# A change to a kernel

A Trainium2 kernel in raw Bass. Each change is traced through the code before it is run; then its result is given, and at the end why.

## The inputs

From the reference program:

~~~python
kernel_name = 'mk_xattn_ffn_d4_seqx_r8_e317d5'
~~~

The reference program's inputs, by name, type and shape:

~~~text
x: float32 [4, 256, 128]
ctx_2048: float32 [4, 256, 256]
mask_BxS2_fk1: float32 [4, 256]
mask_BxS2_if0: int32 [4, 256]
L0_xattn_W_src: float32 [256, 256]
L0_xattn_b_src: float32 [256]
L0_xattn_W_tgt: float32 [128, 128]
L0_xattn_b_tgt: float32 [128]
L0_xattn_W_out: float32 [128, 256]
L0_xattn_b_out: float32 [128]
L0_ffn_Wg: float32 [4, 128, 4]
L0_ffn_bg: float32 [4, 4]
L0_ffn_W1: float32 [4, 128, 512]
L0_ffn_b1: float32 [4, 512]
L0_ffn_W2: float32 [4, 512, 128]
L0_ffn_b2: float32 [4, 128]
L1_xattn_w_qkv: float32 [384, 128]
L1_xattn_w_proj: float32 [128, 128]
L1_xattn_b_proj: float32 [128]
L1_ffn_q_w: float32 [1024, 128]
L1_ffn_k_w: float32 [1024, 128]
L1_ffn_v_w: float32 [64, 128, 128]
L1_ffn_o_w: float32 [64, 128, 128]
L1_ffn_sel_v_w: float32 [64, 128]
L1_ffn_sel_o_w: float32 [64, 128]
L1_ffn_route_scale: float32 [1]
L2_xattn_W_in: float32 [128, 128]
L2_xattn_b_in: float32 [128]
L2_xattn_g_res: float32 [128]
L2_xattn_g_init: float32 [256]
L2_ffn_centroids: float32 [8, 128]
L2_ffn_ln_g: float32 [8, 128]
L2_ffn_ln_b: float32 [8, 128]
L2_ffn_w1: float32 [8, 512, 128]
L2_ffn_b1: float32 [8, 512]
L2_ffn_w2: float32 [8, 128, 512]
L2_ffn_b2: float32 [8, 128]
L3_xattn_Wq: float32 [128, 1024]
L3_xattn_Wkv: float32 [256, 2048]
L3_xattn_null_kv: float32 [2, 64]
L3_xattn_Wout: float32 [1024, 128]
L3_xattn_ln_scale: float32 [128]
L3_xattn_ln_bias: float32 [128]
L3_ffn_w_router: float32 [128, 32]
L3_ffn_w_gate: float32 [32, 128, 128]
L3_ffn_w_up: float32 [32, 128, 128]
L3_ffn_w_down: float32 [32, 128, 128]
~~~

## The kernel

This version passes the check below. Parts that the changes do not touch are left out, as marked.

~~~python
from contextlib import ExitStack
import numpy as np
import concourse.bass as bass
from concourse import mybir
F32 = mybir.dt.float32
BF16 = mybir.dt.bfloat16
I32 = mybir.dt.int32
ALU = mybir.AluOpType
ACT = mybir.ActivationFunctionType
AX = mybir.AxisListType
P = 128
B, S, D = 4, 256, 128
# ... lines 13 to 22 left out
        self.engine, self.semaphore, self.count = engine, semaphore, 0
# ... lines 24 to 32 left out
class Norm:
# ... lines 34 to 41 left out
    def statistics(self, dve, chain, n, src, eps, rms, h, places=None, twice=False):
# ... lines 43 to 45 left out
        tiles = range(h * NT // 2, (h + 1) * NT // 2)
        half = slice(tiles.start, tiles.stop)
        for t in tiles:
            ins = dve.bn_stats(k_stats[:, t, :], src[:, t, :])
        chain.then(ins)
        for t in tiles:
            ins = dve.bn_aggr(mean_var[:, t, :], k_stats[:, t, :])
        chain.then(ins)
        if rms:
            chain.then(dve.tensor_tensor(var_eps[:, half], mean_var[:, half, 0], mean_var[:, half, 0], ALU.mult))
            chain.then(dve.tensor_tensor(var_eps[:, half], var_eps[:, half], mean_var[:, half, 1], ALU.add))
            dve.tensor_scalar(var_eps[:, half], var_eps[:, half], eps, None, ALU.add).then_inc(self.var_ready, 1)
        elif twice:
            dve.tensor_scalar(var_eps[:, half], mean_var[:, half, 1], 1.0 + eps, eps * eps, ALU.mult, ALU.add)\
                .then_inc(self.var_ready, 1)
        else:
            dve.tensor_scalar(var_eps[:, half], mean_var[:, half, 1], eps, None, ALU.add).then_inc(self.var_ready, 1)
    def vector(self, dve, chain, n, src, dst, eps, rms=False, twice=False, between=None):
        k = self.k
        for h in range(2):
            self.statistics(dve, chain, n, src, eps, rms, h, twice=twice)
        if between:
            between(dve, chain)
        for t in range(NT):
            if t % (NT // 2) == 0:
                dve.wait_ge(self.rstd_ready, 2 * n + t // (NT // 2) + 1)
            if rms:
                ins = dve.tensor_scalar(dst[:, t, :], src[:, t, :], k.rstd[:, t:t + 1], None, ALU.mult)
            else:
                ins = dve.tensor_scalar(dst[:, t, :], src[:, t, :], k.mean_var[:, t, 0:1], k.rstd[:, t:t + 1],
                                        ALU.subtract, ALU.mult)
            ins.then_inc(self.ready, 1)
    def gpsimd(self, pool, n, places=None):
        k = self.k
        rstd, var_eps = (places["rstd"], places["var_eps"]) if places else (k.rstd[:, :], k.var_eps[:, :])
        for h in range(2):
            half = slice(h * NT // 2, (h + 1) * NT // 2)
# ... lines 83 to 95 stand in the diff
            act.wait_ge(self.turned, 2 * n + h + 1)
            act.activation(dst[:, h * HALF:(h + 1) * HALF], k.bank[banks[h]], ACT.Copy, scale=scale)\
                .then_inc(self.T_ready, 1)
def packed_attention(k, name, number, NH, HD, key_tiles, masked, eps, W, ahead=None):
    NHG = NH // 4
    R_MASK = 96
    R_MAX = R_MASK + (1 if masked else 0)
    ROWS = R_MAX + 3
    NK = key_tiles * P
    STEPS = NHG * key_tiles
    NG1 = TPB * NH * NK // HALF
    HPG = HALF // NK
    PER = NG1 // STEPS
    LAG = STEPS if masked else 2
    SHARES = 1 if masked else 2
    HPS = NH // SHARES
    scale = float(HD) ** -0.5
    assert PER * STEPS == NG1 and NH * HD == D and len(TERMS) * HD <= R_MASK
    k.carve_from(0)
    QS = [k.carve(BF16, NH, S) for _ in range(2)]
    KS = [k.carve(BF16, NH, NK) for _ in range(2)]
    VA = [k.carve(F32, key_tiles, NH, SLOT) for _ in range(2)]
    NM = k.carve(F32, B, NH, TPB)
    NMr = k.carve(F32, P)
    NMp = [k.carve(BF16, P) for _ in range(3)]
    vtmp = k.carve(F32, HALF)
    mark = k.carve_mark()
    q32, k32 = k.carve(F32, T), k.carve(F32, T)
    qp = [k.carve(BF16, T) for _ in range(3)]
    kp = [k.carve(BF16, T) for _ in range(3)]
    k.carve_back(mark)
    PT = [k.carve(F32, 4 * S) for _ in range(2)]
    OT = k.carve(F32, NHG, T)
    OTn = [k.carve(F32, NHG, P) for _ in range(2)]
    R = k.carve(F32, NT, NH)
    RX = [k.carve(F32, NH * SLOT) for _ in range(2)]
    if masked:
# ... lines 133 to 136 left out
    use = k.norm_use[number]
# ... lines 138 to 140 left out
    q_psum = count("q_psum", 2)
    k_psum = count("k_psum", 2)
    v_psum = count("v_psum", B)
    biased = count("biased", 4 if masked else 0)
    part = count("part", 8)
    rest = count("rest", 8)
    c_part = count("c_part", 2 if masked else 0)
    c_rest = count("c_rest", 2 if masked else 0)
    stored = count("stored", 16 * 12)
    c_stored = k.c_stored
    loaded = [[count(f"loaded{i}{j}", 2 * k.loads_of(name)) for j in range(SHARES)] for i in range(2)]
    v_sb = count("v_sb", B)
    p1_psum = count("p1_psum", B * NG1)
    p1_max = count("p1_max", B * NG1)
    nm_psum = count("nm_psum", B)
    nm_part = count("nm_part", 2 * B)
    nm_rest = count("nm_rest", 2 * B)
    nm_loaded = count("nm_loaded", 48 * B)
    p2_psum = count("p2_psum", B * STEPS)
    p2_exp = count("p2_exp", B * STEPS)
    av_done = count("av_done", B * STEPS)
    av_out = count("av_out", B * NHG)
    den_psum = count("den_psum", 1)
    den_ready = count("den_ready", 1)
    wide_ready = count("wide_ready", NT)
    bc_psum = count("bc_psum", NT)
    normed = count("normed", NT)
    out_psum = count("out_psum", NT)
    PIECES = [(what, h) for h in range(2) for what in ("k", "q")]
    def first_of(m):
        return 4 * (m // 2) + m % 2 + 1
    def last_of(m):
        return first_of(m) + 2
    def piece(m):
        what, h = PIECES[m]
        cols = slice(h * HALF, (h + 1) * HALF)
        return (k.bank[2 + h], k32, kp, cols) if what == "k" else (k.bank[h], q32, qp, cols)
    def tensor(pe):
# ... lines 179 to 185 stand in the diff
        for h in range(2):
            cols = slice(h * HALF, (h + 1) * HALF)
            if masked:
                for c in range(2):
                    ins = pe.matmul(bank[2 + h][:, :], W("k")[:, c, :], k.ctxT[:, c, cols], start=c == 0, stop=c == 1)
                ins.then_inc(k_psum.semaphore, 1)
        for h in range(2):
            cols = slice(h * HALF, (h + 1) * HALF)
            pe.wait_ge(k.norm.T_ready, 2 * use + h + 1)
            if not masked:
                pe.matmul(bank[2 + h][:, :], W("k"), k.xnT[:, cols], start=True, stop=True).then_inc(k_psum.semaphore, 1)
            pe.matmul(bank[h][:, :], W("q"), k.xnT[:, cols], start=True, stop=True).then_inc(q_psum.semaphore, 1)
        if masked:
            ahead.pe_counts(pe)
            ahead.pe_plugs(pe)
        def values(b):
            if b >= 1:
                pe.wait_ge(*v_sb.at(b))
                pe.wait_ge(*nm_rest.at(2 * b))
            for t in range(TPB):
                tt = b * TPB + t
                if masked:
                    for c in range(2):
                        ins = pe.matmul(bank[7][:, t * P:(t + 1) * P], k.ctxT[:, c, tt * P:(tt + 1) * P],
                                        W("v")[:, c, :], start=c == 0, stop=c == 1)
                else:
                    ins = pe.matmul(bank[7][:, t * P:(t + 1) * P], k.xnT[:, tt * P:(tt + 1) * P], W("v"),
                                    start=True, stop=True)
            ins.then_inc(v_psum.semaphore, 1)
        def first_pass(b, n):
            g = b * NG1 + n
            if g >= 2:
                pe.wait_ge(*p1_max.at(g - 1))
            t, h0 = n % TPB, n // TPB * HPG
            for j in range(HPG):
                ins = pe.matmul(bank[g % 2][:, j * NK:(j + 1) * NK],
                                QS[b % 2][0:R_MAX, h0 + j, t * P:(t + 1) * P],
                                KS[b % 2][0:R_MAX, h0 + j, :], start=True, stop=True)
            ins.then_inc(p1_psum.semaphore, 1)
        def second_pass(b, s):
            g = b * STEPS + s
            hg, kt = s // key_tiles, s % key_tiles
            if g >= 2:
                pe.wait_ge(*p2_exp.at(g - 1))
            for j in range(4):
                ins = pe.matmul(bank[2 + 2 * (g % 2) + j // 2][:, (j % 2) * S:(j % 2 + 1) * S],
                                KS[b % 2][0:ROWS, 4 * hg + j, kt * P:(kt + 1) * P],
                                QS[b % 2][0:ROWS, 4 * hg + j, :], start=True, stop=True)
            ins.then_inc(p2_psum.semaphore, 1)
        def denominators(b, hg):
            pe.wait_ge(*av_out.at(b * NHG + hg + 1))
            for t in range(b * TPB, (b + 1) * TPB):
                first = S + (t * NHG + hg) * 4
                ins = pe.matmul(bank[6][:, first:first + 4], OT[:, hg, t * P:(t + 1) * P], W("pick"),
                                start=True, stop=True)
            if b == B - 1 and hg == NHG - 1:
                ins.then_inc(den_psum.semaphore, 1)
        def weighted_values(b, s):
            g = b * STEPS + s
            hg, kt = s // key_tiles, s % key_tiles
            pe.wait_ge(*p2_exp.at(g + 1))
            if s == 0:
                pe.wait_ge(*v_sb.at(b + 1))
            if kt == 0 and g >= 1:
                denominators(*divmod(b * NHG + hg - 1, NHG))
            for j in range(4):
                ins = pe.matmul(bank[6][SLOT * j:SLOT * (j + 1), 0:S], VA[b % 2][:, kt, 4 * hg + j, :],
                                PT[g % 2][:, j * S:(j + 1) * S], start=kt == 0, stop=kt == key_tiles - 1,
                                tile_position=(0, SLOT * j))
            ins.then_inc(av_done.semaphore, 1)
        for b in range(B + 1):
# ... lines 257 to 262 stand in the diff
                        pe.wait_ge(*loaded[b % 2][u // (STEPS // SHARES)].at(k.loads_of(name) * (b // 2 + 1)))
                    for i in range(PER):
                        first_pass(b, PER * u + i)
                if u == LAG - 1 and b < B:
                    values(b)
                if u >= LAG and b > 0:
                    s = u - LAG
                    if s == 0:
                        pe.wait_ge(*nm_loaded.at(48 * b))
                        if masked and b == 1:
                            pe.wait_ge(ahead.z_ready, 2)
                    second_pass(b - 1, s)
                    if s > 0:
                        weighted_values(b - 1, s - 1)
                if u == STEPS and b < B:
                    pe.wait_ge(*p1_max.at(NG1 * (b + 1)))
                    pe.wait_ge(*v_sb.at(b + 1))
                    pe.transpose(bank[7][0:TPB * NH, 0:P], NM[:, b, :, :].rearrange("p h t -> p (h t)"),
                                 k.ident[:, :]).then_inc(nm_psum.semaphore, 1)
                    if masked and b == 0:
                        ahead.pe_sums(pe)
            if b > 0:
                weighted_values(b - 1, STEPS - 1)
        denominators(B - 1, NHG - 1)
        def spread(t):
            pe.wait_ge(*wide_ready.at(t + 1))
            if t >= 3:
                pe.wait_ge(*normed.at(t - 2))
            for hg in range(NHG):
                ins = pe.matmul(bank[1 + t % 3][:, hg * P:(hg + 1) * P], RX[t % 2][:, hg * P:(hg + 1) * P],
                                k.ident[:, :], start=True, stop=True)
            ins.then_inc(bc_psum.semaphore, 1)
        def project(t):
            pe.wait_ge(*normed.at(t + 1))
            if t >= 4:
                pe.wait_ge(k.x_tiles, NT * number + t - 3)
            dst = bank[4 + t % 4][:, 0:P]
            if masked:
                pe.matmul(dst, k.xnT[:, t * P:(t + 1) * P], W("ox"), start=True, stop=False)
            for hg in range(NHG):
                ins = pe.matmul(dst, OTn[t % 2][:, hg, :], W("o")[:, hg, :], start=hg == 0 and not masked,
# ... lines 304 to 310 left out
    def scalar(act):
        k.norm.scalar(act, use, k.xnT)
        for pair in range(2):
            for m in (2 * pair, 2 * pair + 1):
                src, f32, parts, cols = piece(m)
                if masked:
                    act.wait_ge(*biased.at(m + 1))
                    src = f32[:, cols]
                else:
                    act.wait_ge(*(k_psum, q_psum)[m % 2].at(PIECES[m][1] + 1))
                act.activation(parts[0][:, cols], src, ACT.Copy).then_inc(part.semaphore, 1)
            for m in (2 * pair, 2 * pair + 1):
                src, f32, parts, cols = piece(m)
                act.wait_ge(*rest.at(first_of(m)))
                act.activation(parts[1][:, cols], f32[:, cols], ACT.Copy).then_inc(part.semaphore, 1)
        if masked:
# ... lines 327 to 355 left out
    def gpsimd(pool):
        if not masked:
# ... lines 358 to 362 left out
        def fill_queries(i):
            chained(pool.memset(QS[i][:, :, :], 0.0))
            if masked:
                chained(pool.memset(QS[i][R_MASK:R_MASK + 1, :, :], 1.0))
        if masked:
            ahead.pool_consts(pool)
            fill_queries(0)
            k.norm.gpsimd(pool, use)
# ... lines 371 to 374 left out
        else:
# ... lines 376 to 378 left out
            k.norm.gpsimd(pool, use)
# ... lines 380 to 386 left out
    def sync(sp):
# ... lines 388 to 411 left out
        def load(b, share):
# ... lines 413 to 427 left out
            if masked:
# ... lines 429 to 432 left out
        if not masked:
# ... lines 434 to 443 left out
        if masked:
# ... lines 445 to 447 left out
        for b in range(B):
# ... lines 449 to 461 left out
            if masked and b == B - 2:
                k.load_later(sp, ("l0f",))
        if masked:
            k.load_later(sp, ("l1x", "l1f", "l1v", "l2f_small"))
    def vector(dve, chain):
# ... lines 467 to 469 left out
        k.norm.vector(dve, chain, use, k.x, k.xn, eps, between=between if masked else None)
        bank = k.bank
        if masked:
            ahead.dve_hits(dve, chain)
        dve.wait_ge(k.weights[name], 16)
        if masked:
            dve.wait_ge(k.mask_ready, 1)
            for m in range(4):
                src, f32, parts, cols = piece(m)
                dve.wait_ge(*(k_psum, q_psum)[m % 2].at(PIECES[m][1] + 1))
                dve.scalar_tensor_tensor(out=f32[:, cols], in0=src, scalar=W(("bk", "bq")[m % 2]),
                                         in1=k.mask_bc[:, cols], op0=ALU.add, op1=ALU.mult).then_inc(biased.semaphore, 1)
        for pair in range(2):
            for m in (2 * pair, 2 * pair + 1):
                src, f32, parts, cols = piece(m)
                dve.wait_ge(*part.at(first_of(m)))
                dve.tensor_tensor(f32[:, cols], f32[:, cols] if masked else src, parts[0][:, cols], ALU.subtract)\
                    .then_inc(rest.semaphore, 1)
            for m in (2 * pair, 2 * pair + 1):
                src, f32, parts, cols = piece(m)
# ... lines 490 to 492 left out
            if masked and pair == 0:
                ahead.dve_bounds(dve)
        if masked:
# ... lines 496 to 501 left out
        def values(b):
# ... lines 503 to 506 left out
            src = bank[7][:, 0:TPB * P].rearrange("p (t h d) -> p t h d", t=TPB, h=NH)
            if masked:
# ... lines 509 to 531 left out
        for b in range(B + 1):
            for u in range(STEPS + LAG):
# ... lines 534 to 536 left out
                if u == LAG - 1 and b < B:
                    values(b)
                    if masked and b == 0:
# ... lines 540 to 547 left out
                if u == STEPS + 1 and b < B:
# ... lines 549 to 553 left out
                    if masked and b == 0:
# ... lines 555 to 584 left out
def dense_experts(k, name, number, E, W, routing):
# ... lines 586 to 593 left out
    xl = None if routing else k.carve(F32, NT, D)
# ... lines 595 to 599 left out
    use = k.norm_use[number]
# ... lines 601 to 611 left out
    up_psum = count("up_psum", FT * ITEMS * ROUNDS)
    h_ready = count("h_ready", FT * ITEMS * ROUNDS)
    down_psum = count("down_psum", ITEMS * ROUNDS)
    combined = count("combined", ITEMS * ROUNDS)
    hT_ready = count("hT_ready", 0 if routing else E)
    acc = k.xn
    def x_for(pe, e, half):
        cols = slice(half * HALF, (half + 1) * HALF)
        return k.xnT[:, cols] if routing else hT[e % 2][:, cols]
    def tensor(pe):
        bank = k.bank
        pe.wait_ge(k.weights[name], 16 if routing else 32)
        def up(r, i):
            g = r * ITEMS + i
            e, half = i // 2, i % 2
            if not routing and half == 0:
                pe.wait_ge(*hT_ready.at(e + 1))
            for f in range(FT):
                if g >= 1:
                    pe.wait_ge(*h_ready.at(FT * (g - 1) + f + 1))
                pe.matmul(bank[f], W("w1")[:, e, f * P:(f + 1) * P], x_for(pe, e, half), start=True, stop=True)\
                    .then_inc(up_psum.semaphore, 1)
        def down(r, i):
            g = r * ITEMS + i
            pe.wait_ge(*h_ready.at(FT * (g + 1)))
            if g >= 2:
                pe.wait_ge(*combined.at(g - 1))
            for t in range(TPH):
                for f in range(FT):
                    ins = pe.matmul(bank[4 + g % 2][:, t * P:(t + 1) * P], H[g % 2][:, f, t * P:(t + 1) * P],
                                    W("w2")[:, i // 2, f, :], start=f == 0, stop=f == FT - 1)
            ins.then_inc(down_psum.semaphore, 1)
        def turn(r, h):
            for t in range(h * TPH, (h + 1) * TPH):
                pe.wait_ge(*combined.at(r * ITEMS - 1 + h))
                ins = pe.transpose(bank[6 + h][:, (t % TPH) * P:(t % TPH + 1) * P], k.xn[:, t, :], k.ident[:, :])
            ins.then_inc(turned.semaphore, 1)
        for r in range(ROUNDS):
# ... lines 650 to 656 stand in the diff
            else:
                turn(r, 0)
                pe.wait_ge(*T_ready.at(2 * r - 1))
                up(r, 0)
                turn(r, 1)
                pe.wait_ge(*T_ready.at(2 * r))
            for t in range(NT):
                ins = pe.matmul(bank[6][:, t * E:(t + 1) * E], k.xnT[:, t * P:(t + 1) * P], W("router")[:, r, :],
                                start=True, stop=True)
            ins.then_inc(logits_psum.semaphore, 1)
            if not routing:
                up(r, 0)
            up(r, 1)
            down(r, 0)
            pe.wait_ge(*cw_ready.at(r + 1))
            for t in range(NT):
                ins = pe.transpose(bank[6 + t // TPH][0:E, (t % TPH) * P:(t % TPH + 1) * P], cw[:, t, :],
                                   k.ident[:, :])
                if t % TPH == TPH - 1:
                    ins.then_inc(cwT_psum.semaphore, 1)
            up(r, 2)
            down(r, 1)
            for t in range(NT):
                pe.wait_ge(*cwT_sb.at(2 * r + t // TPH + 1))
                ins = pe.matmul(bank[6 + t // TPH][:, (t % TPH) * P:(t % TPH + 1) * P], cwT[0:E, t * P:(t + 1) * P],
                                W("b2")[0:E, :], start=True, stop=True)
                if t % TPH == TPH - 1:
                    ins.then_inc(b2_psum.semaphore, 1)
            for i in range(3, ITEMS):
                up(r, i)
                down(r, i - 1)
            down(r, ITEMS - 1)
    def scalar(act):
        bank = k.bank
        act.wait_ge(k.weights[name], 16 if routing else 32)
        def hidden(r, i):
            g = r * ITEMS + i
            if g >= 2:
# ... lines 695 to 702 left out
        for r in range(ROUNDS):
            if r == 0:
                k.norm.scalar(act, use, k.xnT)
                if not routing:
                    k.norm2.scalar(act, 1, xlT, banks=(4, 5))
# ... lines 708 to 720 left out
    def vector(dve, chain):
        bank = k.bank
        k.norm.vector(dve, chain, use, k.x, k.xn, 1e-5)
        dve.wait_ge(k.weights[name], 16 if routing else 32)
        if not routing:
            dve.wait_ge(k.norm.ready, NT * (use + 1))
            k.norm2.vector(dve, chain, 1, k.xn, xl, 1e-5)
        falling = W("falling").unsqueeze(1).broadcast_to(shape)
        for r in range(ROUNDS):
            dve.wait_ge(*logits_psum.at(r + 1))
            src = bank[6][:, 0:NT * E].rearrange("p (t e) -> p t e", t=NT)
            if routing:
                chain.then(dve.tensor_tensor(logits, src, W("bg")[:, r, :].unsqueeze(1).broadcast_to(shape), ALU.add))
            else:
                chain.then(dve.tensor_copy(logits, src))
# ... lines 736 to 771 left out
        dve.tensor_tensor(k.x[:, :, :], k.x[:, :, :], k.xn[:, :, :], ALU.add).then_inc(k.x_tiles, NT)
        dve.wait_ge(k.x_tiles, NT * (number + 1))
    def gpsimd(pool):
        k.norm.gpsimd(pool, use)
        if not routing:
            k.norm2.gpsimd(pool, 1)
            pool.wait_ge(k.weights[name], 16 if routing else 32)
            pool.wait_ge(k.norm2.T_ready, 4)
# ... lines 780 to 787 left out
def gated_attention(k, name, number, W):
    NH, E = 8, 8
# ... lines 790 to 807 left out
    use = k.norm_use[number]
# ... lines 809 to 833 left out
    def tensor(pe):
        bank = k.bank
        k.norm.tensor(pe, use, k.xn)
        pe.wait_ge(k.weights[name], 16)
        pe.wait_ge(k.norm.T_ready, 2 * use + 2)
# ... lines 839 to 850 left out
        def experts(block, src, weights, h):
            for t in range(NT):
                n = block * NT + t
                for c in range(2):
                    if n >= 2:
                        pe.wait_ge(first_half if c == 0 else scaled_ready, n - 1)
                    ins = pe.matmul(bank[2 * (n % 2) + c], src[:, t * P:(t + 1) * P],
# ... lines 858 to 861 left out
        for h in range(NH + 1):
# ... lines 863 to 881 left out
            if h < NH:
                for b in range(B):
                    pe.wait_ge(exp_ready, B * h + b + 1)
                    for kt in range(TPB):
                        for t in range(TPB):
                            ins = pe.transpose(bank[4 + b][:, kt * S + t * P:kt * S + (t + 1) * P],
                                               PR[:, b, t, kt * P:(kt + 1) * P], k.ident[:, :])
# ... lines 889 to 898 left out
    def scalar(act):
        bank = k.bank
        k.norm.scalar(act, use, k.xnT)
# ... lines 902 to 955 left out
    def vector(dve, chain):
        bank = k.bank
        k.norm.vector(dve, chain, use, k.x, k.xn, 1e-5)
# ... lines 959 to 986 left out
        def sum_first_half(n, dst, scalars, first):
            dve.wait_ge(ex_psum, n + 1)
            for e in range(HALF_E):
                src = bank[2 * (n % 2)][:, e * P:(e + 1) * P]
                scalar = scalars[:, n % NT, e:e + 1]
                if e == 0 and first:
                    ins = dve.tensor_scalar(dst, src, scalar, None, ALU.mult)
                else:
                    ins = dve.scalar_tensor_tensor(out=dst, in0=src, scalar=scalar, in1=dst, op0=ALU.mult, op1=ALU.add)
# ... lines 996 to 1040 left out
    def gpsimd(pool):
        k.norm.gpsimd(pool, use)
# ... lines 1043 to 1063 left out
class PatchAhead:
# ... lines 1065 to 1073 left out
        self.before = k.carve(F32, TPB)
# ... lines 1075 to 1087 left out
        self.plug_psum = k.sem("patch_plug_psum")
        self.gap_ready = k.sem("patch_gap_ready")
# ... lines 1090 to 1094 left out
    def pool_consts(self, pool):
# ... lines 1096 to 1105 left out
        pool.affine_select(out=self.upto, in_=self.upto, compare_op=ALU.is_ge, fill=0.0, base=0, pattern=[[1, P]],
# ... lines 1107 to 1110 left out
        pool.affine_select(out=self.upto16, in_=self.upto16, compare_op=ALU.is_ge, fill=0.0, base=0,
# ... lines 1112 to 1121 left out
        bank = self.k.bank
# ... lines 1123 to 1170 left out
    def dve_rows(self, dve, chain):
        k = self.k
        rstd = k.ctx_work["rstd"]
        dve.wait_ge(k.weights["l2x"], 16)
        dve.wait_ge(k.norm_ctx.rstd_ready, 2)
        chain.then(dve.tensor_scalar(rstd, rstd, KEEP, None, ALU.mult))
        for t in range(NT):
            ins = dve.scalar_tensor_tensor(out=self.u[:, t, :], in0=k.ctx_sb[:, t, 0:D], scalar=rstd[:, t:t + 1],
                                           in1=self.W("g_init"), op0=ALU.mult, op1=ALU.mult)
        ins.then_inc(self.u_ready, 1)
    def dve_keep(self, dve):
        for j in range(TPB):
            dve.wait_ge(self.decay_ready, j + 1)
            flat = self.decay[j].rearrange("p b s -> p (b s)").rearrange("p (a n) -> p a n", a=2)
            dve.scalar_tensor_tensor(out=flat, in0=self.k.pair(4), scalar=self.least[:, j:j + 1], in1=flat,
                                     op0=ALU.is_ge, op1=ALU.mult).then_inc(self.kept, 1)
    def pe_sums(self, pe):
        pe.wait_ge(self.kept, TPB)
        pe.wait_ge(self.u_ready, 1)
        for t in range(NT):
            b = t // TPB
            for j in range(TPB):
                ins = pe.matmul(self.k.bank[4 + t // 4][:, (t % 4) * P:(t % 4 + 1) * P],
                                self.decay[j][:, b, (t % TPB) * P:(t % TPB + 1) * P], self.u[:, b * TPB + j, :],
                                start=j == 0, stop=j == TPB - 1)
            if t % 4 == 3:
                ins.then_inc(self.sums_psum, 1)
    def dve_take(self, dve):
        for h in range(2):
            dve.wait_ge(self.sums_psum, h + 1)
            dve.tensor_tensor(self.z[:, 4 * h:4 * h + 4, :], self.k.bank[4 + h].rearrange("p (t d) -> p t d", t=4),
                              self.W("b").unsqueeze(1).broadcast_to([P, 4, P]), ALU.add).then_inc(self.z_ready, 1)
def patch_attention(k, name, number, W, ahead):
    k.carve_from(REGION_B)
    xr = k.carve(F32, NT, D)
    xrT = k.carve(F32, T)
    out_psum = k.sem(f"{name}_out_psum")
    ahead_added = k.sem(f"{name}_ahead_added")
# ... lines 1209 to 1215 stand in the diff
                pe.wait_ge(k.norm2.T_ready, t // 4 + 1)
            if t >= 4:
                pe.wait_ge(k.x_tiles, NT * number + t - 3)
            pe.matmul(out(t), xrT[:, t * P:(t + 1) * P], W("w"), start=True, stop=True).then_inc(out_psum, 1)
    def scalar(act):
        act.wait_ge(k.weights[name], 16)
        k.norm2.scalar(act, 0, xrT, banks=(6, 7), scale=W("g_res"))
    def vector(dve, chain):
        k.norm2.vector(dve, chain, 0, k.x, xr, 1e-5, twice=True)
        for t in range(NT):
            if t % 4 == 0:
                dve.wait_ge(ahead_added, t // 4 + 1)
            dve.wait_ge(out_psum, t + 1)
            dve.tensor_tensor(k.x[:, t, :], k.x[:, t, :], out(t), ALU.add).then_inc(k.x_tiles, 1)
        dve.wait_ge(k.x_tiles, NT * (number + 1))
    def gpsimd(pool):
        k.norm2.gpsimd(pool, 0)
        pool.wait_ge(ahead.z_ready, 2)
        for h in range(2):
            half = slice(4 * h, 4 * h + 4)
            pool.wait_ge(k.norm2.ready, 4 * h + 4)
            pool.tensor_tensor(k.x[:, half, :], k.x[:, half, :], ahead.z[:, half, :], ALU.add).then_inc(ahead_added, 1)
    def sync(sp):
        sp.wait_ge(k.x_tiles, NT * number)
        for later in ("l3x", "l3x_small", "l3f_small"):
            if later in k.dram:
                k.load_weights(sp, k.dram, later)
    return tensor, scalar, vector, gpsimd, sync
def null_key_attention(k, name, number, W):
    PAIRS, DH = 8, 64
    NK = S + 1
    ITEMS = 2 * B
    CHUNKS = ("q", "k", "q", "k", "v", "v")
    MADE_IN = ((0, 1), (2, 3), (4,), (5,))
    k.carve_from(REGION_B)
    q = [[k.carve(F32, T) for _ in range(2)] for _ in range(2)]
    kT = [k.carve(F32, B, NK) for _ in range(2)]
    V = [k.carve(F32, NT, P) for _ in range(2)]
    mark = k.carve_mark()
    PR = [k.carve(F32, TPB, NK) for _ in range(4)]
    PT = [k.carve(F32, TPB, S) for _ in range(4)]
    end = k.carve_mark()
    k.carve_back(mark)
    y = k.carve(F32, NT, D)
    yn = k.carve(F32, NT, D)
    k.carve(F32, 4 * TPB)
    ENT = k.carve(F32, T)
    k.carve_back(end)
    free_a = k.region["A"][:, L3F_WORDS:]
    in_a = free_a.shape[1] // T
    oT = [free_a[:, p * T:(p + 1) * T] for p in range(in_a)]
    oT += [k.carve(F32, T) for _ in range(PAIRS - in_a)]
    EN = k.carve(F32, NT, 2 * PAIRS)
    NVW = k.carve(F32, D)
    NM, den, rec = (k.carve(F32, 4, TPB) for _ in range(3))
    use = k.norm_use[number]
    HEADS = 2 * PAIRS
    def sem(what):
        return k.sem(f"{name}_{what}")
    null_ready = sem("null_ready")
    nvw_psum = sem("nvw_psum")
    nvw_sb = sem("nvw_sb")
    proj_psum = sem("proj_psum")
    proj_sb = sem("proj_sb")
    score_psum = sem("score_psum")
    max_ready = sem("max_ready")
    exp_ready = sem("exp_ready")
    rec_ready = sem("rec_ready")
    prob_ready = sem("prob_ready")
    pt_psum = sem("pt_psum")
    pt_sb = sem("pt_sb")
    av_psum = sem("av_psum")
    av_sb = sem("av_sb")
    ent_psum = sem("ent_psum")
    ent_sb = sem("ent_sb")
    out_psum = sem("out_psum")
# ... lines 1292 to 1298 stand in the diff
        ins.then_inc(nvw_psum, 1)
        pe.wait_ge(k.norm.T_ready, 2 * use + 2)
        pe.wait_ge(nvw_sb, 1)
        def project(p, c):
            n, h, what = len(CHUNKS) * p + c, c // 2 % 2 if c < 4 else c - 4, CHUNKS[c]
            cols, dst = slice(p * P, (p + 1) * P), bank[6 + n % 2]
            if n >= 2:
                pe.wait_ge(proj_sb, n - 1)
            if what == "q":
                ins = pe.matmul(dst, W("q")[:, cols], k.xnT[:, h * HALF:(h + 1) * HALF], start=True, stop=True)
            elif what == "k":
                for c in range(2):
                    ins = pe.matmul(dst, W("k")[:, c, cols], k.ctxT[:, c, h * HALF:(h + 1) * HALF],
                                    start=c == 0, stop=c == 1)
            else:
                for t in range(4):
                    for c in range(2):
                        ins = pe.matmul(dst[:, t * P:(t + 1) * P], k.ctxT[:, c, (4 * h + t) * P:(4 * h + t + 1) * P],
                                        W("v")[:, c, cols], start=c == 0, stop=c == 1)
            ins.then_inc(proj_psum, 1)
        def scores(g):
            p, b, j = g // ITEMS, g % ITEMS // 2, g % 2
            if j == 0 and b % 2 == 0:
                pe.wait_ge(proj_sb, len(CHUNKS) * p + b + 2)
            if g >= 2:
                pe.wait_ge(exp_ready, g - 1)
            for t in range(TPB):
                tt = b * TPB + t
                ins = pe.matmul(bank[2 * (g % 2) + t][:, 0:NK], q[p % 2][j][:, tt * P:(tt + 1) * P],
                                kT[p % 2][:, b, :], start=True, stop=True)
            ins.then_inc(score_psum, 1)
        def turn(g):
            pe.wait_ge(prob_ready, g + 1)
            if g >= 2:
                if g % 2 == 0:
                    pe.wait_ge(av_sb, g // 2)
                else:
                    pe.wait_ge(pt_sb, g - 1)
            for kt in range(TPB):
                for t in range(TPB):
                    ins = pe.transpose(bank[4 + g % 2][:, kt * S + t * P:kt * S + (t + 1) * P],
                                       PR[g % 4][:, t, kt * P:(kt + 1) * P], k.ident[:, :])
# ... lines 1341 to 1365 left out
        for t in range(NT):
            ins = pe.transpose(bank[t // 4][0:HEADS, (t % 4) * P:(t % 4 + 1) * P], EN[:, t, :], k.ident[:, :])
# ... lines 1368 to 1378 left out
    def scalar(act):
        bank = k.bank
        k.norm.scalar(act, use, k.xnT)
# ... lines 1382 to 1390 left out
        def projections(p, c):
            n, h, what = len(CHUNKS) * p + c, c // 2 % 2 if c < 4 else c - 4, CHUNKS[c]
            src = bank[6 + n % 2]
            act.wait_ge(proj_psum, n + 1)
            if what == "q":
                for j in range(2):
                    ins = act.activation(q[p % 2][j][:, h * HALF:(h + 1) * HALF], src, ACT.Copy, scale=W("half")[:, j:j + 1])
            elif what == "k":
                ins = act.activation(kT[p % 2][:, 2 * h:2 * h + 2, 0:S], src.rearrange("p (b n) -> p b n", b=2), ACT.Copy)
            else:
                ins = act.activation(V[p % 2][:, 4 * h:4 * h + 4, :], src.rearrange("p (t n) -> p t n", t=4), ACT.Copy)
# ... lines 1402 to 1420 left out
    def vector(dve, chain):
        bank = k.bank
        k.norm.vector(dve, chain, use, k.x, k.xn, 1e-5)
# ... lines 1424 to 1464 left out
    def gpsimd(pool):
        k.norm.gpsimd(pool, use)
# ... lines 1467 to 1484 left out
def sparse_experts(k, name, number, W):
    E = 32
# ... lines 1487 to 1501 left out
    slot_row = k.carve(F32, SLOTS)
    k.carve_back(mark)
    y = k.carve(F32, ST, P)
    logits, tagged, chosen, exps = (k.carve(F32, NT, E) for _ in range(4))
    upto = k.carve(F32, P)
    ones = k.carve(F32, P)
    slot_id = k.carve(F32, ST)
    maxima, top, place, slot, total, gate, fits = (k.carve(F32, NT) for _ in range(7))
    use = k.norm_use[number]
    def sem(what):
        return k.sem(f"{name}_{what}")
    consts = sem("consts")
    logits_psum = sem("logits_psum")
    shifted = sem("shifted")
    exps_ready = sem("exps_ready")
    chosen_ready = sem("chosen_ready")
    place_psum = sem("place_psum")
    slot_ready = sem("slot_ready")
    to_slot_ready = sem("to_slot_ready")
    to_slot_pool = sem("to_slot_pool")
    slot_psum = sem("slot_psum")
    from_slot_ready = sem("from_slot_ready")
    buf_psum = sem("buf_psum")
    buf_sb = sem("buf_sb")
    gate_psum = sem("gate_psum")
    up_psum = sem("up_psum")
    silu_ready = sem("silu_ready")
    hid_ready = sem("hid_ready")
    yT_psum = sem("yT_psum")
    yT_sb = sem("yT_sb")
    y_psum = sem("y_psum")
    y_sb = sem("y_sb")
    out_psum = sem("out_psum")
    def of(g):
        return slice(groups[g][0] * ROOM, groups[g][1] * ROOM)
    def width(g):
        return (groups[g][1] - groups[g][0]) * ROOM
    def out_bank(t):
# ... lines 1540 to 1546 stand in the diff
        for t in range(NT):
            ins = pe.matmul(bank[0][:, t * E:(t + 1) * E], k.xnT[:, t * P:(t + 1) * P], W("router"), start=True, stop=True)
        ins.then_inc(logits_psum, 1)
        pe.wait_ge(chosen_ready, 1)
        pe.matmul(bank[1][:, 0:NT * E], upto, chosen.rearrange("p t e -> p (t e)"), start=True, stop=True)
        for t in range(NT - 1):
            ins = pe.matmul(bank[1][:, (t + 1) * E:NT * E], ones,
                            chosen[:, t:t + 1, :].broadcast_to([P, NT - 1 - t, E]), start=False, stop=True,
                            skip_group_check=True)
        ins.then_inc(place_psum, 1)
        pe.wait_ge(slot_ready, 1)
        for t in range(NT):
            ins = pe.matmul(bank[6 + t // 4][:, (t % 4) * P:(t % 4 + 1) * P], slot[:, t:t + 1].broadcast_to([P, P]),
                            k.ident[:, :], start=True, stop=True)
        ins.then_inc(slot_psum, 1)
        for t in range(NT):
            pe.wait_ge((to_slot_ready, to_slot_pool)[t % 2], t // 2 + 1)
            for g in range(NG):
                ins = pe.matmul(bank[g][:, 0:width(g)], k.xn[:, t, :], to_slot[:, t, of(g)], start=t == 0, stop=t == NT - 1)
                if t == NT - 1:
                    ins.then_inc(buf_psum, 1)
        for g, (first, end) in enumerate(groups):
            pe.wait_ge(buf_sb, g + 1)
            for what, dst, done in (("gate", bank[3 + g], gate_psum), ("up", bank[g], up_psum)):
                for e in range(first, end):
                    ins = pe.matmul(dst[:, (e - first) * ROOM:(e - first + 1) * ROOM], W(what)[:, e, :],
                                    bufT[:, e * ROOM:(e + 1) * ROOM], start=True, stop=True)
                ins.then_inc(done, 1)
        for g, (first, end) in enumerate(groups):
            pe.wait_ge(hid_ready, g + 1)
            for e in range(first, end):
                ins = pe.matmul(bank[3 + g][:, (e - first) * ROOM:(e - first + 1) * ROOM], W("down")[:, e, :],
                                hid[:, e * ROOM:(e + 1) * ROOM], start=True, stop=True)
            ins.then_inc(yT_psum, 1)
        pe.wait_ge(yT_sb, NG)
        for s in range(ST):
            ins = pe.transpose(bank[s // 4][:, (s % 4) * P:(s % 4 + 1) * P], yT[:, s * P:(s + 1) * P], k.ident[:, :])
# ... lines 1584 to 1596 left out
    def scalar(act):
        bank = k.bank
        k.norm.scalar(act, use, k.xnT)
# ... lines 1600 to 1615 left out
    def vector(dve, chain):
        bank = k.bank
        k.norm.vector(dve, chain, use, k.x, k.xn, 1e-5)
# ... lines 1619 to 1623 left out
        dve.tensor_tensor(k.x[:, :, :], k.x[:, :, :], k.xn[:, :, :], ALU.add).then_inc(chosen_ready, 1)
# ... lines 1625 to 1657 left out
    def gpsimd(pool):
        k.norm.gpsimd(pool, use)
# ... lines 1660 to 1665 left out
        pool.affine_select(out=upto, in_=upto, compare_op=ALU.is_ge, fill=0.0, base=0, pattern=[[1, P]],
# ... lines 1667 to 1721 left out
class Kit:
    def __init__(self, nc, ctx, dram):
# ... lines 1724 to 1726 left out
        self.xn = sb("xn", [P, NT, D])
# ... lines 1728 to 1730 left out
        self.ident = sb("ident", [P, P])
# ... lines 1732 to 1736 left out
        self.mask_col = sb("mask_col", [P, NT])
        self.region = {"A": sb("region_a", [P, 8192]), "C": sb("region_c", [P, 4352]), "D": sb("region_d", [P, 4508]), "E": sb("region_e", [P, 584])}
        self.work = sb("work", [P, WORK])
        self.region["B"] = self.work[:, 0:REGION_B]
        self.psum = ctx.enter_context(nc.psum_tensor("psum", [P, 8, HALF], F32))
        self.bank = [self.psum[:, i, :] for i in range(8)]
        self.at = 0
        self.counts = {}
        self.c_stored = self.sem("c_stored")
        self.q_dram = {n: dram["scratch"](f"q_parts{n}") for n in (0, 2)}
        self.k_dram = {n: dram["scratch"](f"k_parts{n}") for n in (0, 2)}
        self.c_dram = dram["scratch"]("ctx_parts")
        self.weights = {n: self.sem(f"{n}_weights") for n in WEIGHTS if not n.endswith("_small")}
        self.x_tiles = self.sem("x_tiles")
        self.out_stored = self.sem("out_stored")
        self.x_loaded = self.sem("x_loaded")
        self.ctx_loaded = self.sem("ctx_loaded")
        self.mask_loaded = self.sem("mask_loaded")
        self.consts_ready = self.sem("consts_ready")
        self.ctx_turned = self.sem("ctx_turned")
        self.ctxT_ready = self.sem("ctxT_ready")
        self.mask_ready = self.sem("mask_ready")
        self.pool_chain = self.sem("pool_chain")
        self.pool_count = 0
        self.norm = Norm(self, "norm")
        self.norm2 = Norm(self, "inner_norm")
        self.norm_use = {0: 0, 1: 1, 2: 2, 3: 3, 5: 4, 6: 5, 7: 6}
        self.norm_plain = Norm(self, "plain_norm", turns=False)
        self.norm_ctx = Norm(self, "ctx_norm", turns=False)
        self.ctx_work = {"stats": sb("ctx_stats", [P, NT, 6])[:, :, :], "mean_var": sb("ctx_mean_var", [P, NT, 2])[:, :, :],
                         "var_eps": sb("ctx_var_eps", [P, NT])[:, :], "rstd": sb("ctx_rstd", [P, NT])[:, :]}
        self.lens = sb("lens", [P, NT], I32)
    def sem(self, name):
        return self.ctx.enter_context(self.nc.semaphore(name))
    def count(self, name, total):
        if name not in self.counts:
            self.counts[name] = [self.sem(name), 0]
# ... lines 1774 to 1779 stand in the diff
        size = int(np.prod(shape))
        words = size if dtype != BF16 else size // 2
        flat = self.work[:, self.at:self.at + words]
        self.at += words
        assert self.at <= WORK, (self.at, WORK)
        if dtype != F32:
            flat = flat.bitcast(dtype)
        names = [f"a{i}" for i in range(len(shape))]
        if len(shape) == 1:
            return flat
        return flat.rearrange(f"p ({' '.join(names)}) -> p {' '.join(names)}", **dict(zip(names, shape)))
    def carve_mark(self):
        return self.at
    def carve_back(self, mark):
        self.at = mark
    def carve_from(self, start):
        self.at = start
    def loads_of(self, name):
        return 16 * (len(TERMS) + (3 + 1 if name == "l0x" else 3 + 3))
    def weight_views(self, name, layout, *more):
        region, at = WEIGHTS[name]
        views = {}
        if more:
            rest = self.weight_views(*more)
            views = {what: rest(what) for what, *_ in more[1]}
        for what, *shape in layout:
            size = int(np.prod(shape))
            flat = self.region[region][:, at:at + size]
            if len(shape) > 1:
                names = [f"a{i}" for i in range(len(shape))]
                flat = flat.rearrange(f"p ({' '.join(names)}) -> p {' '.join(names)}", **dict(zip(names, shape)))
            views[what] = flat
            at += size
        return lambda what: views[what]
    def load_weights(self, engine, dram, name):
        region, at = WEIGHTS[name]
        src = dram[name]
        engine.dma_start(self.region[region][:, at:at + src.shape[1]], src)\
# ... lines 1818 to 1836 left out
def load_and_prepare(k, dram):
    def tensor(pe):
        pe.wait_ge(k.consts_ready, 1)
        pe.wait_ge(k.ctx_loaded, 16)
        for c in range(2):
            for t in range(NT):
                ins = pe.transpose(k.bank[2 * c + t // 4][:, (t % 4) * P:(t % 4 + 1) * P],
                                   k.ctx_sb[:, t, c * P:(c + 1) * P], k.ident[:, :])
                if t % 4 == 3:
                    ins.then_inc(k.ctx_turned, 1)
# ... lines 1847 to 1853 left out
    def gpsimd(pool):
        pool.memset(k.minus_half[:, :], -0.5)
        pool.memset(k.ident[:, :], 0.0).then_inc(k.pool_chain, 1)
        k.pool_count += 1
        pool.wait_ge(k.pool_chain, k.pool_count)
        pool.affine_select(out=k.ident[:, :], in_=k.ident[:, :], compare_op=ALU.not_equal, fill=1.0,
# ... lines 1860 to 1901 left out
def expert_weights(w1, w2):
    E = w2.shape[0]
    return [w1.reshape(P, -1), w2.reshape(E, 4, P, D).transpose(2, 0, 1, 3).reshape(P, -1)]
def pack(i):
    f = {n: np.asarray(a) for n, a in i.items()}
    w = {}
    src, wo = f["L0_xattn_W_src"], f["L0_xattn_W_out"]
    w["l0x"] = [tiles(src[:D].T), tiles(src[D:].T), f["L0_xattn_W_tgt"].T, wo[:, :D].T, tiles(slots(wo[:, D:].T, 8)),
# ... lines 1910 to 1942 left out
def kernel(**inputs):
# ... lines 1944 to 1954 left out
    for name, a in arrays.items():
        fed[f"in_{name}"] = a
        dram[name] = nc.dram_tensor(f"in_{name}", a.shape, mybir.dt.from_np(a.dtype), kind="ExternalInput").ap()
    dram["scratch"] = lambda name: nc.dram_tensor(name, (3 * P, T), BF16, kind="Internal").ap()
# ... lines 1959 to 1962 left out
~~~

## The check

Each version is built for the chip and then run in the instruction-level simulator with its race detector on. The run must end, and the outputs must be finite and agree with the reference within bounds. A version can fail by a data race, a semaphore race, a deadlock, NaN or inf, wrong values, a read of memory that it has not written, or a refusal by the build. The simulator fills memory that was never written with NaN and refuses most reads of bytes that still belong to an earlier tile.

## Change 1, to the kernel above

~~~diff
--- before.py
+++ after.py
@@ -83,13 +83,16 @@
             pool.wait_ge(self.var_ready, 2 * n + h + 1)
             pool.tensor_tensor(rstd[:, half], var_eps[:, half], k.minus_half[:, half], ALU.pow)\
                 .then_inc(self.rstd_ready, 1)
-    def tensor(self, pe, n, src, banks=(6, 7)):
+    def tensor(self, pe, n, src, banks=(6, 7), fill=(24, 12, 12), spare=0):
         k = self.k
         for t in range(NT):
+            if t % 4 == 0:
+                k.fill(pe, fill[t // 4], spare)
             pe.wait_ge(self.ready, NT * n + t + 1)
             ins = pe.transpose(k.bank[banks[t // 4]][:, (t % 4) * P:(t % 4 + 1) * P], src[:, t, :], k.ident[:, :])
             if t % 4 == 3:
                 ins.then_inc(self.turned, 1)
+        k.fill(pe, fill[2], spare)
     def scalar(self, act, n, dst, banks=(6, 7), scale=1.0):
         k = self.k
         for h in range(2):
@@ -179,7 +182,7 @@
         bank = k.bank
         if masked:
             ahead.pe_ends(pe)
-        k.norm.tensor(pe, use, k.xn)
+        k.norm.tensor(pe, use, k.xn, fill=(0, 0, 0) if masked else (40, 12, 0))
         pe.wait_ge(k.weights[name], 16)
         if masked:
             pe.wait_ge(k.ctxT_ready, 4)
@@ -257,6 +260,7 @@
             for u in range(STEPS + LAG):
                 if u < STEPS and b < B:
                     if b == 0 and u == 0:
+                        k.fill(pe, 50, 4)
                         pe.wait_ge(*rest.at(first_of(3)))
                         pe.wait_ge(*part.at(first_of(3)))
                     if u % (STEPS // SHARES) == 0:
@@ -650,7 +654,7 @@
             if r == 0:
                 k.norm.tensor(pe, use, k.xn)
                 if not routing:
-                    k.norm2.tensor(pe, 1, xl, banks=(4, 5))
+                    k.norm2.tensor(pe, 1, xl, banks=(4, 5), fill=(12, 12, 12))
                 pe.wait_ge(k.norm.T_ready, 2 * use + 2)
                 if routing:
                     up(r, 0)
@@ -1209,7 +1213,7 @@
     def out(t):
         return k.bank[4 + t % 4][:, 0:P] if t % 4 < 2 else k.bank[t % 4][:, 0:P]
     def tensor(pe):
-        k.norm2.tensor(pe, 0, xr, banks=(6, 7))
+        k.norm2.tensor(pe, 0, xr, banks=(6, 7), fill=(40, 12, 12), spare=4)
         pe.wait_ge(k.weights[name], 16)
         for t in range(NT):
             if t % 4 == 0:
@@ -1292,7 +1296,7 @@
     y_ready = sem("y_ready")
     def tensor(pe):
         bank = k.bank
-        k.norm.tensor(pe, use, k.xn)
+        k.norm.tensor(pe, use, k.xn, fill=(40, 12, 12))
         pe.wait_ge(k.weights[name], 32)
         for p in range(PAIRS):
             ins = pe.matmul(bank[0][0:HEADS, 0:D], W("nv")[:, p, :], W("o")[:, p, :], start=p == 0, stop=p == PAIRS - 1)
@@ -1540,7 +1544,7 @@
         return k.bank[3 + t % 5][:, 0:P]
     def tensor(pe):
         bank = k.bank
-        k.norm.tensor(pe, use, k.xn)
+        k.norm.tensor(pe, use, k.xn, fill=(100, 12, 8))
         pe.wait_ge(k.weights[name], 32)
         pe.wait_ge(consts, 1)
         pe.wait_ge(k.norm.T_ready, 2 * use + 2)
@@ -1774,6 +1778,10 @@
         semaphore, base = self.counts[name]
         self.counts[name][1] += total
         return Count(semaphore, base)
+    def fill(self, pe, n, spare):
+        same = self.ident[:, :].bitcast(BF16)
+        for _ in range(n):
+            pe.matmul(self.bank[spare][:, 0:2 * P], same[:, 0:P], same, start=True, stop=True)
     def pair(self, i):
         return self.psum[:, i:i + 2, :]
     def carve(self, dtype, *shape):
~~~

### Trace

1. The diff, hunk by hunk.
 - `Norm.tensor` gains `fill=(24, 12, 12), spare=0`. It calls `k.fill` before the `ready` wait at t=0 (`fill[0]`) and t=4 (`fill[1]`), and once after the loop (`fill[2]`). It touches bank `spare`.
 - `packed_attention`: `(0, 0, 0)` if masked, else `(40, 12, 0)`, on bank 0.
 - `packed_attention`, main loop: `k.fill(pe, 50, 4)` at b=0, u=0, on bank 4.
 - `dense_experts`: the first norm takes the defaults; norm2 takes (12, 12, 12), on bank 0.
 - `patch_attention`: (40, 12, 12), on bank 4.
 - `null_key_attention`: (40, 12, 12), on bank 0.
 - `sparse_experts`: (100, 12, 8), on bank 0.
 - `Kit.fill`: a bf16 view of `ident`, and a matmul into `bank[spare][:, 0:256]`. No semaphore.
 - `gated_attention` is unedited, so it picks up the defaults.

2. Are the operands legal? `ident` is [128, 128] fp32, so the bf16 view is [128, 256]. The stationary operand is `same[:, 0:P]`, 128 by 128, and the moving operand is 128 by 256. The output is 128 by 256 fp32, 1024 bytes per partition, within one 2 KiB bank. Both inputs are bf16 in SBUF. The fp32 words are 0 and 0x3F800000, so the bf16 halves are 0 and 1.0: finite. Each matmul has `start=True, stop=True`, so no open sum is left by the fill itself. Legal.

3. Is `ident` written before the first fill? `load_and_prepare.tensor` begins with `pe.wait_ge(k.consts_ready, 1)` and then transposes with `k.ident`. Layer 0 uses counts of 0 in its norm, and its later fill follows matmuls that read `ctxT`. The read of `ident` is covered.

4. Loop indices: t=0 gives `fill[0]`, t=4 gives `fill[1]`, the tail gives `fill[2]`. With NT=8 no index exceeds 2. No semaphore increments are added or dropped, so no count moves.

5. Does a fill on bank 0 meet an old reader at the dense layers? Layer 1 follows the masked attention. There, bank 0 is last used by `first_pass`; PE waits `p1_max.at(NG1 * (b + 1))` before the NM transpose, for b=3 as well. The later `spread` uses banks 1 to 3 and `project` uses 4 to 7. Bank 0 is drained before layer 1. The same holds for layer 3 after layer 2.

6. Layers 2 and 6 follow dense experts, where bank 0 is `bank[f]` with f=0. The last `down(r, ITEMS - 1)` waits `h_ready.at(FT * (g + 1))`, so every reader of the up banks has finished. Layer 5 follows patch attention: `out(t)` uses banks 4, 5, 2, 3, never 0. Both of its norms are clear of bank 0 readers.

7. Layer 7 follows null-key attention, where EN transposes land in banks 0 and 1 before the projection; the wait on `ent_sb` and the final output banks are in the omitted lines. Layer 4 writes bank 4 after gated attention, whose last bank 4 reader is also omitted. No verdict is drawn from either.

8. The fill inside `packed_attention` writes bank 4, columns 0 to 255, in both the masked and the unmasked instance. The unmasked case: q and k use banks 0 to 3, values uses bank 7, `weighted_values` bank 6, `second_pass` banks 2 to 5 (g odd uses banks 4 and 5). The first use of bank 4 comes later, at g=1, on the same engine with `start=True`. The previous layer's bank 4 reader is the `combined` read; its wait lies in the norm's `ready` chain, since DVE runs the next norm after it.

9. The masked case: who holds bank 4 at that moment? `dve_keep` has `in0=self.k.pair(4)`, with `pair(i)` being `self.psum[:, i:i + 2, :]`, so it reads all 512 columns of banks 4 and 5, for j=0 and j=1, comparing them with `self.least`. It increments `kept` once per j.

10. When was `pair(4)` filled? The PE calls into `ahead` in this layer are `pe_ends` at the start, `pe_counts` and `pe_plugs` after the q and k matmuls, and `pe_sums` at b=0, u=STEPS. `pe_sums` itself waits `self.kept` for TPB=2 before it overwrites banks 4 and 5. So the data that `dve_keep` reads was put there by an earlier call. Nothing from `pe_plugs` to b=0, u=0 on PE is anything but function definitions. The bodies of `pe_counts` and `pe_plugs` are omitted, but the position of the printed calls bounds the write.

11. Does anything make PE wait for `kept` before the fill? At b=0, u=0 the order is `k.fill(pe, 50, 4)`, then `pe.wait_ge(*rest.at(first_of(3)))`, then `part`. Both waits follow the fill, and neither names `kept`. On DVE, `dve_bounds` comes only after the pair 0 splits, and `dve_keep` also needs `decay_ready`. The printed `kept` wait is only in `pe_sums`, after LAG=STEPS trips.

12. Trip by hand: PE finishes `pe_plugs`, then issues 50 matmuls into `bank[4][:, 0:256]` at once. DVE still has keep to perform. The first fill replaces the values in columns 0 to 255 with 0 and 1. The Trainium skill's PSUM page says that a TensorE write and a VectorE read in one bank and quadrant at the same time are a collision and must be semaphore-guarded. No semaphore holds the fill behind the read in `dve_keep`. An early fill would spoil the kept decay mask, and so `z`.

13. Forecast. Operands, `ident`, counts and bank 0 at the traced layers close by their waits. The open fault is the masked layer 0 fill of bank 4 between `pe_plugs` and the reads in `dve_keep`, with no wait for `kept` before it. The race detector should report it ahead of any wrong values.

Verdict before the run: it fails with a data race (chance of passing: 8 in 100).

### Result

The version failed with a data race.

~~~text
PsumBankConflict: PSUM bank conflict (core 0): Activation READ(psum) and the earlier PE WRITE(psum) both use PSUM bank 4, partitions 0-31, and nothing orders them: the earlier instruction is PE instruction #104 and engine Activation is only synchronized with PE instructions through #57.
Prior Instruction I-173 :  PE Matmult out=[dt.float32@psum_set+2048:[[4096, 128], [1, 256]]] in=[dt.bfloat16@ident_set:[[256, 128], [1, 256]], dt.bfloat16@ident_set:[[256, 128], [1, 128]]] start_tensor_calc=True stop_tensor_calc=True tile_size=(128, 128) tile_position=(0, 0) 
Current Instruction I-6113 : ACT Activation wait:S[patch_plug_psum]>=1 out=[dt.float32@work_set+14627:[[26282, 128], [1, 1024]]] in=[dt.float32@psum_set+2048:[[4096, 128], [1, 1024]], dt.float32@work_set+13571:[[26282, 128], [1, 1]], 1, 0] func=ActivationFunctionType.Relu  update:S[patch_gap_ready]++1
~~~

## Trying a fix

Steps 8 to 12 found this unordered write: PE #104 is the masked `k.fill(pe, 50, 4)`. The reported bank 4 reader is instead the Activation Relu behind `patch_plug_psum`, another reader of that pair. The masked fill needs a drained bank: bank 0 after the `rest` and `part` waits.

~~~diff
--- before.py
+++ after.py
@@ -261,7 +261,10 @@
                 if u < STEPS and b < B:
                     if b == 0 and u == 0:
-                        k.fill(pe, 50, 4)
+                        if not masked:
+                            k.fill(pe, 50, 4)
                         pe.wait_ge(*rest.at(first_of(3)))
                         pe.wait_ge(*part.at(first_of(3)))
+                        if masked:
+                            k.fill(pe, 50, 0)
                     if u % (STEPS // SHARES) == 0:
                         pe.wait_ge(*loaded[b % 2][u // (STEPS // SHARES)].at(k.loads_of(name) * (b // 2 + 1)))
~~~

The sixth `rest` follows every `biased` read on DVE, so bank 0 is drained, and `first_pass` already overwrites it there with `start=True`. The masked fill still precedes the `loaded` wait, and no count or space changes. The remaining risk is a hidden second fault: the bank 4 fill after gated attention or the bank 0 fill after null-key attention, whose last readers are partly in left-out lines. That risk is moderate. Chance of passing: 83 in 100.

The patched version passed the check.

The run confirms that the masked fill on bank 0, behind the `rest` and `part` waits, meets no unordered reader; the patched version was not run on a chip. The printed lines order the fill only after the `biased` reads of bank 0. Some bodies of the `ahead` calls are left out, so that no side job still reads that bank rests on the run. The patch cures the fault and adds no wait. It gives up the masked fill's place ahead of those two waits, so it no longer fills that gap. The bank 4 fill after gated attention and the bank 0 fill after null-key attention, named as risks, passed unchanged.

## Why change 1 failed

The Trainium skill's PSUM page decides the case: two engines in one bank and quadrant need a semaphore between them. Before the change, the next printed PE write to that bank was in `pe_sums`, behind `pe.wait_ge(self.kept, TPB)`; that this wait also covers the Activation read is likely, through `decay_ready`. On a chip the page gives `PSUM_COLLISION` and wrong read data on overlap, and an early fill would alter the plugs. Not run on a chip.

The trace in hindsight. The forecast was right, and step 11 decided it: no wait on the consumers of the plugs in banks 4 and 5 stands before the fill. The reader differs. Step 9 took the VectorE read in `dve_keep`; the message names an Activation read whose issuing code is left out. The message shows the Activation read unordered with the fill, and the printed lines show no wait that orders the read in `dve_keep` before it; only the Activation pair was reported.

Step 8 on the unmasked case holds, and the patched version keeps that fill on bank 4. Step 7 left two places open on left-out lines; the patched version keeps those fills as well and passed.

To carry over. When filler matmuls are added to a PSUM bank, list every other engine that still reads or writes that bank from earlier work, side jobs included, and find the wait on PE that covers each access before the first filler. Check too that no accumulation group of the PE is still open there.
